# Two graph-transformer layers: masked attention, gated norms, and a SiLU feed-forward

A Trainium2 kernel in raw Bass, and a series of changes to it. Each change is traced through the code, then its result is given.

The kernel runs two attention layers over 128 graphs of 64 nodes, in 32 groups of 256 tokens. In `layer0` a step g handles the attention of group g, the feed-forward of f = g - 1 and the last two norms of e = g - 2; in `layer1` it handles the front of g, the back of b = g - 1 and the final norm of g - 2. TensorE writes PSUM banks (`A`, `B`, `ACC` in `layer0`, `one` and `two` in `layer1`), ScalarE and VectorE empty them, and GpSimd adds rows and takes the inverse roots. Each engine has its own instruction stream and its own loop. Cumulative semaphore counts, mostly `TILES * g + t + 1`, order every write of a shared buffer or bank after the reads before it.

## The inputs

The reference program's inputs, by name, type and shape:

~~~text
x: float32 [128, 64, 384]
adj: float32 [128, 64, 64]
L0_gnn_wq: float32 [384, 384]
L0_gnn_bq: float32 [384]
L0_gnn_wk: float32 [384, 384]
L0_gnn_bk: float32 [384]
L0_gnn_wv: float32 [384, 384]
L0_gnn_bv: float32 [384]
L0_gnn_wo: float32 [384, 384]
L0_gnn_bo: float32 [384]
L0_gnn_w1: float32 [384, 1536]
L0_gnn_b1: float32 [1536]
L0_gnn_w2: float32 [1536, 384]
L0_gnn_b2: float32 [384]
L0_gnn_alpha1: float32 [384]
L0_gnn_gamma1: float32 [384]
L0_gnn_alpha2: float32 [384]
L0_gnn_gamma2: float32 [384]
L1_gnn_Wq: float32 [384, 384]
L1_gnn_Wk: float32 [384, 384]
L1_gnn_Wv: float32 [384, 384]
L1_gnn_bv: float32 [384]
L1_gnn_Wo: float32 [384, 384]
L1_gnn_bo: float32 [384]
~~~

## The kernel

This version passes the check below. Parts that the changes do not touch are left out, as marked.

~~~python
from contextlib import ExitStack
import concourse.bass as bass
from concourse import mybir
F32 = mybir.dt.float32
F32R = mybir.dt.float32r
ALU = mybir.AluOpType
ACT = mybir.ActivationFunctionType
AX_X = mybir.AxisListType.X
P = 128
GRAPHS, NODES, D = 128, 64, 384
TOKENS = GRAPHS * NODES
TILES = 2
GROUP = TILES * P
GB = GROUP // NODES
NG = TOKENS // GROUP
KT = D // P
H0, H1 = 8, 12
DH0, DH1 = D // H0, D // H1
F = 1536
FC = F // P
FP = FC // 2
RING = 3
EPS_RMS, EPS_LN = 1e-6, 1e-5
ROOT = float(D) ** -0.5
# ... lines 25 to 36 left out
def wait(eng, sem, value):
    if not isinstance(value, int) or value > 0:
        eng.wait_ge(sem, value)
def layer0(nc, x, xT, adj, w, w_next, x2, shared):
    VW = DH0 + 1
    VE = H0 // 2 * VW
    with ExitStack() as ctx:
        def sb(name, shape, dt=F32):
            return ctx.enter_context(nc.sbuf_tensor(name, shape, dt))
        def sem(name):
            return ctx.enter_context(nc.semaphore(name))
        bank = [ctx.enter_context(nc.psum_tensor(f"a_bank{i}", [P, 512], F32)) for i in range(8)]
        A, B, ACC = bank[0:3], bank[3:6], bank[6:8]
        wide = {"wq": D, "wk": D, "wv": 2 * VE, "wo": D, "w1": F, "w2": D}
        tall = {n: FC if n == "w2" else KT for n in wide}
        W = {n: [sb(f"a_{n}_{s}", [P, tall[n], wide[n]], F32R) for s in ("hi", "lo")] for n in ("w1", "w2")}
# ... lines 53 to 71 left out
        STAGE_AT = sum(n for name, n in sizes[:[name for name, _ in sizes].index("q")])
# ... lines 73 to 113 left out
        SLOT = KT * 2 * shared["VE1"]
# ... lines 115 to 146 left out
        SECOND = (range(0, 8), range(8, 16), range(16, len(second)))
        N_CONST = 7 + len(rows) + 4
# ... lines 149 to 236 left out
        def _(pe):
# ... lines 238 to 241 left out
            def qk(g):
                wait(pe, xt_lo, g + 1)
                for u in range(3):
                    if isinstance(g, int) and g == 0:
                        pe.wait_ge(w_lo, 1 if u == 0 else 2)
                    if isinstance(g, int) and g == 1:
                        pe.wait_ge(*((q_done, u + 1) if u < 2 else (k_done, 1)))
                    elif not isinstance(g, int) or g > 1:
                        pe.wait_ge(silu_done, FP * (g - 1) - 2 + u)
# ... lines 251 to 257 left out
                    r.then_inc(qk_mm, 1)
            def values(g, t, ffn):
                if isinstance(g, int) and g == 0:
                    pe.wait_ge(w_lo, 3)
                if t == 0:
                    wait(pe, ctxt_lo, TILES * g)
                elif ffn:
                    pe.wait_ge(x1t_lo, TILES * (g - 1) + 1)
                out = B[2 if t == 0 else 0]
                for k in range(KT):
                    r = mm3(out[:, 0:2 * VE], [xt[j][:, k, t * P:(t + 1) * P] for j in range(2)],
                            [W["wv"][j][:, k, :] for j in range(2)], k == 0, k == KT - 1)
                r.then_inc(v_mm, 1)
            def scores(g, t, ffn):
                if t == 0:
                    pe.wait_ge(q_done, 2 * (g + 1))
                    pe.wait_ge(k_done, g + 1)
                    if ffn:
# ... lines 276 to 283 left out
                        r = pe.matmul(out[64 * s:64 * s + 64, h * NODES:(h + b1_ - b0) * NODES],
                                      q[:, k, n * NODES:(n + 1) * NODES],
                                      k_blocks[:, n, b0:b1_, :].rearrange("p b n -> p (b n)"),
                                      start=k == 0, stop=k == KT - 1, skip_group_check=True)
                r.then_inc(s_mm, 1)
            def turn_p(g, t):
                if isinstance(g, int) and g == 0:
                    pe.wait_ge(const_loaded, 16 * N_CONST)
                pe.wait_ge(exp_done, TILES * g + t + 1)
                if t == 0:
                    pe.wait_ge(v_done, TILES * g + 2)
                for h in range(H0 // 2):
                    r = pe.transpose(B[2 * t][:, h * P:(h + 1) * P], prob[:, t, h * P:(h + 1) * P], ident[:])
                r.then_inc(pt_mm, 1)
            def pv(g, t):
                pe.wait_ge(pt_done, TILES * g + t + 1)
                pe.wait_ge(v_swapped[t], 32 * (g + 1))
                pe.wait_ge(v_kept, TILES * g + t + 1)
                if t == 0:
                    pe.wait_ge(biased, TILES * g + 1)
                out = B[1 - t]
                for h in range(H0 // 2):
                    for s in range(2):
                        n = TILES * t + s
                        vv = v_pairs[:, n, :].rearrange("p (r h c) -> p h r c", r=2, h=H0 // 2)[:, h]
                        r = pe.matmul(out[64 * s:64 * s + 64, h * 2 * VW:(h + 1) * 2 * VW].rearrange("p (r c) -> p r c", r=2),
                                      pt[:, t, h * P + 64 * s:h * P + 64 * s + 64], vv, start=True, stop=True,
                                      skip_group_check=True)
                r.then_inc(pv_mm, 1)
            def turn_ctx(g, t):
                pe.wait_ge(ctx_done, TILES * g + t + 1)
                if t == 1:
                    pe.wait_ge(pt_done, TILES * g + 2)
                for k in range(KT):
                    r = pe.transpose(B[1 + t][:, k * P:(k + 1) * P], ctxt[:, t, k * P:(k + 1) * P], ident[:])
                r.then_inc(ct_mm, 1)
# ... lines 320 to 334 left out
            def ffn1(f, p, att):
                if isinstance(f, int) and f == 0 and p == 0:
                    pe.wait_ge(second_lo, len(second))
                if p == 0:
                    pe.wait_ge(x1t_lo, TILES * (f + 1))
                if p < 3 and att:
                    pe.wait_ge(*((q_done, 2 * (f + 1) + p + 1) if p < 2 else (k_done, f + 2)))
                else:
                    pe.wait_ge(silu_done, FP * f + p - 2)
                for s in range(2):
                    m = 2 * p + s
                    for k in range(KT):
                        r = mm3(A[p % 3][:, s * GROUP:(s + 1) * GROUP],
                                [W["w1"][j][:, k, m * P:(m + 1) * P] for j in range(2)],
                                [x1_t[j][:, k, :] for j in range(2)], k == 0, k == KT - 1)
                r.then_inc(f1_mm, 1)
            def ffn2(f, p):
                pe.wait_ge(hid_lo, FP * f + p + 1)
                if p == 0:
                    wait(pe, y2_done, TILES * f)
                for s in range(2):
                    for t in range(TILES):
                        c = s * GROUP + t * P
                        r = mm3(ACC[t][:, 0:D], [hid[j][:, p % RING, c:c + P] for j in range(2)],
                                [W["w2"][j][:, 2 * p + s, :] for j in range(2)],
                                p == 0 and s == 0, p == FP - 1 and s == 1)
                r.then_inc(f2_mm, 1)
            def step(g, att=True, ffn=True, more=True):
# ... lines 363 to 372 left out
                    ffn1(f, 0, att)
                    ffn1(f, 1, att)
                if att:
                    for t in range(TILES):
                        scores(g, t, ffn)
                if ffn:
                    ffn1(f, 2, att)
                    ffn2(f, 0)
                    ffn2(f, 1)
                if att:
                    turn_p(g, 0)
                if ffn:
                    ffn1(f, 3, att)
                if att:
                    pv(g, 0)
                    turn_p(g, 1)
                if ffn:
                    ffn2(f, 2)
                if att:
                    pv(g, 1)
                if ffn:
                    ffn1(f, 4, att)
                    ffn2(f, 3)
                if att:
                    for t in range(TILES):
                        turn_ctx(g, t)
# ... lines 399 to 413 left out
        def _(act):
# ... lines 415 to 424 left out
            def take_q(g):
                wait(act, s_mm, TILES * g)
                act.wait_ge(qk_mm, 3 * g + 1)
                for m in range(2):
                    r = act.activation(q[:, m, :], A[0][:, m * GROUP:(m + 1) * GROUP], ACT.Identity, bias=bq[:, m:m + 1])
                r.then_inc(q_done, 1)
                act.wait_ge(qk_mm, 3 * g + 2)
                act.activation(q[:, 2, :], A[1][:, 0:GROUP], ACT.Identity, bias=bq[:, 2:3])
                for b in range(*SPAN0[0][:2]):
                    r = act.activation(k_blocks[:, :, b, :], A[1][:, GROUP:2 * GROUP].rearrange("p (g n) -> p g n", g=GB),
                                       ACT.Identity, bias=kbias[:, b:b + 1], scale=mask[:, b:b + 1])
                r.then_inc(q_done, 1)
            def keep_v(g, t):
                a, b = TILES * t, TILES * t + 1
                act.wait_ge(v_done, TILES * g + t + 1)
                act.activation(v_pairs[0:64, a, 0:VE], v_nat[0:64, t, 0:VE], ACT.Copy)
                act.activation(v_pairs[64:P, b, VE:2 * VE], v_nat[64:P, t, VE:2 * VE], ACT.Copy).then_inc(v_kept, 1)
            def x1t_high(f, t):
                act.wait_ge(x1t_mm, TILES * f + t + 1)
                wait(act, f1_mm, FP * f)
                act.activation(x1_t[0][:, :, t * P:(t + 1) * P], B[t][:, 0:D].rearrange("p (k n) -> p k n", k=KT),
                               ACT.Copy).then_inc(x1t_hi, 1)
            def hidden(f, p):
                act.wait_ge(f1_mm, FP * f + p + 1)
                wait(act, hid_lo, FP * f + p - 1)
                for s in range(2):
                    m = 2 * p + s
                    r = act.activation(silu[:, p % 2, s * GROUP:(s + 1) * GROUP], A[p % 3][:, s * GROUP:(s + 1) * GROUP],
                                       ACT.Silu, bias=b1[:, m:m + 1])
                r.then_inc(silu_done, 1)
                act.wait_ge(silu_done, FP * f + p + 1)
                wait(act, f2_mm, FP * f + p + 1 - RING)
                act.activation(hid[0][:, p % RING, :], silu[:, p % 2, :], ACT.Copy).then_inc(hid_hi, 1)
            def exp(g, t):
                act.wait_ge(shifted, TILES * g + t + 1)
                act.activation(prob[:, t, :], prob[:, t, :], ACT.Exp).then_inc(exp_done, 1)
            def take_pt(g, t):
                act.wait_ge(pt_mm, TILES * g + t + 1)
                wait(act, pv_mm, TILES * (g - 1) + t + 1)
                act.activation(pt[:, t, :], B[2 * t][:, :], ACT.Copy).then_inc(pt_done, 1)
            def ctxt_high(g, t):
                act.wait_ge(ct_mm, TILES * g + t + 1)
                wait(act, o_mm, TILES * (g - 1) + t + 1)
                act.activation(ctx_t[0][:, t, :], B[1 + t][:, 0:D], ACT.Copy).then_inc(ctxt_hi, 1)
            def square(src, done, out, result, n, t, junk, bias=0.0):
                act.wait_ge(done, n)
                act.activation(junk, src[:, t, :], ACT.Square, bias=bias, scale=ROOT, accum_out=out[:, t:t + 1]).then_inc(result, 1)
            high(first[0], first_loaded[0], w_hi)
            split_x(0)
# ... lines 474 to 478 left out
            def step(g, att=True, ffn=True, late=True, more=True):
                f, e = g - 1, g - 2
                fresh = att and not ffn
                if att:
                    take_q(g)
                if ffn:
                    for t in range(TILES):
                        x1t_high(f, t)
                    hidden(f, 0)
                if att:
                    for t in range(TILES):
                        keep_v(g, t)
                if ffn:
                    hidden(f, 1)
                    hidden(f, 2)
                if late:
                    for t in range(TILES):
                        square(z, mean_done, ssq3, sq3_done, 2 * (e + 1), t, ctxt[:, t, :], bias=nmean_c[:, t:t + 1])
                if fresh:
                    for i in SECOND[0]:
                        second_high(i)
                if att:
                    for t in range(TILES):
                        exp(g, t)
                    for t in range(TILES):
                        take_pt(g, t)
                if ffn:
                    hidden(f, 3)
                    hidden(f, 4)
                if att and more:
                    split_x(g + 1)
# ... lines 510 to 537 left out
        def _(dve):
# ... lines 539 to 567 left out
            def take_v(g, t):
                dve.wait_ge(v_mm, TILES * g + t + 1)
                wait(dve, v_swapped[t], 32 * g)
                wait(dve, v_kept, TILES * (g - 1) + t + 1)
                wait(dve, pv_mm, TILES * (g - 1) + t + 1)
                dve.tensor_tensor(v_nat[:, t, :], B[2 if t == 0 else 0][:, 0:2 * VE],
                                  bv[:].rearrange("p r h c -> p (r h c)"), ALU.add).then_inc(v_done, 1)
            def hidden_low(f, p):
                dve.wait_ge(hid_hi, FP * f + p + 1)
                dve.tensor_tensor(hid[1][:, p % RING, :], silu[:, p % 2, :], hid[0][:, p % RING, :].bitcast(F32),
                                  ALU.subtract).then_inc(hid_lo, 1)
            def soften(g, t):
                s = prob[:, t, :].rearrange("p (h n) -> p h n", h=H0)
                dve.wait_ge(s_mm, TILES * g + t + 1)
                if t == 0:
                    dve.wait_ge(adj_loaded, 16 * (g + 1))
                wait(dve, pt_mm, TILES * (g - 1) + t + 1)
                dve.scalar_tensor_tensor(out=s, in0=B[1 + t][:, :].rearrange("p (h n) -> p h n", h=H0), scalar=SCALE0,
                                         in1=adj_in[:, t, :].unsqueeze(1).broadcast_to([P, H0, NODES]),
                                         op0=ALU.mult, op1=ALU.add).then_inc(biased, 1)
                dve.wait_ge(biased, TILES * g + t + 1)
                dve.tensor_reduce(smax[:, t, :], s, AX_X, ALU.max).then_inc(maxed, 1)
                dve.wait_ge(maxed, TILES * g + t + 1)
                dve.tensor_tensor(s, s, smax[:, t, :].unsqueeze(2).broadcast_to([P, H0, NODES]),
                                  ALU.subtract).then_inc(shifted, 1)
            def take_ctx(g, t):
                o = B[1 - t][:, 0:2 * VE].rearrange("p (h c) -> p h c", c=VW)
                dve.wait_ge(pv_mm, TILES * g + t + 1)
                dve.reciprocal(rden[:, t, :], o[:, :, DH0]).then_inc(rden_done, 1)
                dve.wait_ge(rden_done, TILES * g + t + 1)
                wait(dve, ct_mm, TILES * (g - 1) + t + 1)
                dve.tensor_tensor(ctxt[:, t, :].rearrange("p (h c) -> p h c", h=H0), o[:, :, 0:DH0],
                                  rden[:, t, :].unsqueeze(2).broadcast_to([P, H0, DH0]), ALU.mult).then_inc(ctx_done, 1)
            def ctxt_low(g, t):
                dve.wait_ge(ctxt_hi, TILES * g + t + 1)
                dve.tensor_tensor(ctx_t[1][:, t, :], B[1 + t][:, 0:D], ctx_t[0][:, t, :].bitcast(F32),
                                  ALU.subtract).then_inc(ctxt_lo, 1)
# ... lines 605 to 615 left out
            def take_y2(f, t):
# ... lines 617 to 620 left out
                dve.tensor_tensor(z[:, t, :], ACC[t][:, 0:D], x1_b2[:, t, :], ALU.add).then_inc(y2_done, 1)
            def rms_norm(e):
                dve.wait_ge(rstd2_done, e + 1)
                for t in range(TILES):
                    dve.scalar_tensor_tensor(out=z[:, t, :], in0=z[:, t, :], scalar=rstd2[:, t:t + 1],
                                             in1=rows["alpha2"][:], op0=ALU.mult, op1=ALU.mult).then_inc(z_scaled, 1)
                dve.wait_ge(xres_done, e + 1)
                for t in range(TILES):
                    dve.wait_ge(z_scaled, TILES * e + t + 1)
                    dve.scalar_tensor_tensor(out=z[:, t, :], in0=z[:, t, :], scalar=1.0, in1=x_res[:, t, :], op0=ALU.mult,
                                             op1=ALU.add, accum_out=zsum[:, t:t + 1]).then_inc(z_done, 1)
                dve.wait_ge(z_done, TILES * (e + 1))
                dve.tensor_scalar(nmean[:], zsum[:], -1.0 / D, None, ALU.mult).then_inc(mean_done, 1)
                dve.tensor_scalar(nmean_c[:], zsum[:], -ROOT / D, None, ALU.mult).then_inc(mean_done, 1)
            def layer_norm(e):
                dve.wait_ge(rstd3_done, e + 1)
                for t in range(TILES):
                    dve.tensor_scalar(z[:, t, :], z[:, t, :], nmean[:, t:t + 1], rstd3[:, t:t + 1],
                                      ALU.add, ALU.mult).then_inc(x2_done, 1)
# ... lines 640 to 650 left out
            def step(g, att=True, ffn=True, late=True, more=True):
# ... lines 652 to 658 left out
                    for t in range(TILES):
                        take_v(g, t)
                elif ffn:
                    dve.wait_ge(o_mm, TILES * NG)
                    dve.memset(stage(third[2]), 0.0).then_inc(third_set, 1)
                if late:
                    rms_norm(e)
                if ffn:
                    hidden_low(f, 0)
                    hidden_low(f, 1)
                if fresh:
                    for i in SECOND[0]:
                        split_second(i)
                if att:
                    for t in range(TILES):
                        soften(g, t)
                if ffn:
                    hidden_low(f, 2)
                if late:
                    layer_norm(e)
                if att:
                    take_ctx(g, 0)
                if ffn:
                    hidden_low(f, 3)
                if att:
                    take_ctx(g, 1)
                if ffn:
                    hidden_low(f, 4)
                if att and more:
                    split_x(g + 1)
                if fresh:
                    for i in SECOND[1]:
# ... lines 691 to 704 left out
                elif ffn:
                    for i in range(4):
                        low(third[i], third_hi, i + 1, third_lo)
                if ffn:
                    for t in range(TILES):
                        take_y2(f, t)
            step(0, ffn=False, late=False)
            step(1, late=False)
            with dve.Fori(2, NG - 1) as g:
                step(g)
            step(NG - 1, more=False)
            step(NG, att=False)
            step(NG + 1, att=False, ffn=False)
        @block.gpsimd
        def _(pool):
            pool.memset(half[:], -0.5).then_inc(half_set, 1)
            pool.memset(eps_rms[:], EPS_RMS).then_inc(half_set, 1)
            pool.memset(eps_ln[:], EPS_LN).then_inc(half_set, 1)
            pool.wait_ge(half_set, 3)
            pool.wait_ge(const_loaded, 16 * N_CONST)
            def add_row(tensor, row, t):
                return pool.tensor_tensor(tensor[:, t, :], tensor[:, t, :], rows[row][:], ALU.add)
            def bias_x(g):
                pool.wait_ge(x_loaded, 16 * (g + 1))
                for t in range(TILES):
                    r = add_row(x_bo, "bo", t)
                r.then_inc(xbo_done, 1)
            def bias_res(e):
                pool.wait_ge(res_loaded, 16 * (e + 1))
                for t in range(TILES):
                    r = add_row(x_res, "gamma2", t)
                r.then_inc(xres_done, 1)
            def root(g, mean_sq, ready, ms, ms_done, eps, out, done):
                pool.wait_ge(ready, TILES * (g + 1))
                pool.tensor_tensor(ms[:], mean_sq[:], eps[:], ALU.add).then_inc(ms_done, 1)
                pool.wait_ge(ms_done, g + 1)
                pool.tensor_tensor(out[:], ms[:], half[:], ALU.pow).then_inc(done, 1)
            def step(g, att=True, ffn=True, late=True, more=True):
                f, e = g - 1, g - 2
                if late:
                    root(e, ssq2, sq2_done, ms2, ms2_done, eps_rms, rstd2, rstd2_done)
                    bias_res(e)
                if att:
                    bias_x(g)
                if late:
                    root(e, ssq3, sq3_done, ms3, ms3_done, eps_ln, rstd3, rstd3_done)
                if att:
                    root(g, ssq1, sq1_done, ms1, ms1_done, eps_rms, rstd1, rstd1_done)
                    for t in range(TILES):
                        pool.wait_ge(x1_scaled, TILES * g + t + 1)
                        add_row(x1, "gamma1", t).then_inc(x1_done, 1)
                    for t in range(TILES):
                        pool.wait_ge(x1_done, TILES * g + t + 1)
                        wait(pool, y2_done, TILES * (g - 1) + t + 1)
                        pool.tensor_tensor(x1_b2[:, t, :], x1[:, t, :], rows["b2"][:], ALU.add).then_inc(x1b2_done, 1)
            step(0, ffn=False, late=False)
            step(1, late=False)
            with pool.Fori(2, NG - 1) as g:
# ... lines 763 to 766 left out
def layer1(nc, x2, adj, out, shared):
    VW = DH1 + 1
    VE = H1 // 2 * VW
    S = H1 * NODES
    with ExitStack() as ctx:
        def sb(name, shape, dt=F32):
            return ctx.enter_context(nc.sbuf_tensor(name, shape, dt))
        def sem(name):
            return ctx.enter_context(nc.semaphore(name))
        one = [ctx.enter_context(nc.psum_tensor(f"b_bank{i}", [P, 512], F32)) for i in range(4)]
        two = [ctx.enter_context(nc.psum_tensor(f"b_banks{i}", [P, 1024], F32)) for i in range(2)]
        W = {n: shared["W"][n.lower()] for n in ("Wq", "Wk", "Wv", "Wo")}
# ... lines 779 to 781 left out
        x_in, res, y = sb("b_x", [P, TILES, D]), sb("b_res", [P, TILES, D]), sb("b_y", [P, TILES, D])
        adj_in, bias = sb("b_adj", [P, TILES, NODES]), sb("b_bias", [P, TILES, NODES])
        xt = [sb(f"b_xt_{s}", [P, KT, GROUP], F32R) for s in ("hi", "lo")]
        q = sb("b_q", [P, KT, GROUP])
        k_blocks = sb("b_k_blocks", [P, GB, NB1, NODES])
        v_nat, v_pairs = sb("b_v_nat", [P, TILES, 2 * VE]), sb("b_v_pairs", [P, GB, 2 * VE])
        prob, pt = sb("b_p", [P, TILES, S]), sb("b_pt", [P, TILES, S])
        ctxt = sb("b_ctx", [P, TILES, D])
        ctx_t = [sb(f"b_ctxt_{s}", [P, TILES, D], F32R) for s in ("hi", "lo")]
        smax, samax, rden = (sb(f"b_{n}", [P, TILES, H1]) for n in ("smax", "samax", "rden"))
        ysum, nmean, nmean_c, ssq = (sb(f"b_{n}", [P, TILES]) for n in ("ysum", "nmean", "nmean_c", "ssq"))
        var, rstd = sb("b_var", [P, TILES]), sb("b_rstd", [P, TILES])
        pairs_zeroed = sem("b_pairs_zeroed")
# ... lines 795 to 809 left out
        def _(sp):
# ... lines 811 to 828 left out
            load_adj(0)
            def step(g, front=True, back=True, late=True, more=True):
                if front and more:
                    load_x(g + 1)
                if late:
                    store(g - 2)
                if back:
                    load_res(g - 1)
                if front:
                    for t in range(TILES):
                        swap_v(g, t)
                    if more:
                        load_adj(g + 1)
# ... lines 842 to 850 left out
        def _(pe):
            def mm3(out, lhs, rhs, first, last):
                for n, (a, b) in enumerate(((0, 0), (1, 0), (0, 1))):
                    r = pe.matmul(out, lhs[a], rhs[b], start=first and n == 0, stop=last and n == 2)
                return r
            def turn_x(g, t):
                pe.wait_ge(x_loaded, 16 * (g + 1))
                wait(pe, k_done, g)
                for k in range(KT):
                    r = pe.transpose(one[1 + t][:, k * P:(k + 1) * P], x_in[:, t, k * P:(k + 1) * P], ident[:])
                r.then_inc(xt_mm, 1)
            def qk(g):
                pe.wait_ge(xt_lo, TILES * (g + 1))
                wait(pe, ctxt_lo, TILES * (g - 1))
                for u in range(3):
# ... lines 866 to 872 left out
                    r.then_inc(qk_mm, 1)
            def values(g, t):
                if t == 0:
                    wait(pe, y_done, TILES * (g - 1))
                else:
                    pe.wait_ge(q_done, 2 * g + 1)
                out = one[3 if t == 0 else 0]
                for k in range(KT):
                    r = mm3(out[:, 0:2 * VE], [xt[j][:, k, t * P:(t + 1) * P] for j in range(2)],
                            [W["Wv"][j][:, k, :] for j in range(2)], k == 0, k == KT - 1)
                r.then_inc(v_mm, 1)
            def scores(g, t, back):
                pe.wait_ge(q_done, 2 * (g + 1))
                pe.wait_ge(k_done, g + 1)
                if back:
                    pe.wait_ge(pt_done, TILES * (g - 1) + t + 1)
                for k in range(KT):
                    b0, b1_, h = SPAN1[k]
                    for s in range(2):
                        n = TILES * t + s
                        r = pe.matmul(two[t][64 * s:64 * s + 64, h * NODES:(h + b1_ - b0) * NODES],
                                      q[:, k, n * NODES:(n + 1) * NODES],
                                      k_blocks[:, n, b0:b1_, :].rearrange("p b n -> p (b n)"),
                                      start=True, stop=True, skip_group_check=True)
                r.then_inc(s_mm, 1)
            def turn_p(g, t):
                pe.wait_ge(exp_done, TILES * g + t + 1)
                if t == 0:
                    wait(pe, y_done, TILES * g)
                for h in range(H1 // 2):
                    r = pe.transpose(two[t][:, h * P:(h + 1) * P], prob[:, t, h * P:(h + 1) * P], ident[:])
                r.then_inc(pt_mm, 1)
            def pv(g, t, front):
                pe.wait_ge(pt_done, TILES * g + t + 1)
                pe.wait_ge(v_swapped[t], 32 * (g + 1))
                pe.wait_ge(v_kept, TILES * g + t + 1)
                if front:
                    pe.wait_ge(*((q_done, 2 * (g + 2)) if t == 0 else (k_done, g + 2)))
                for s in range(2):
                    for h in range(H1 // 2):
                        n = TILES * t + s
                        vv = v_pairs[:, n, :].rearrange("p (r h c) -> p h r c", r=2, h=H1 // 2)[:, h]
                        r = pe.matmul(one[1 + t][64 * s:64 * s + 64, h * 2 * VW:(h + 1) * 2 * VW].rearrange("p (r c) -> p r c", r=2),
                                      pt[:, t, h * P + 64 * s:h * P + 64 * s + 64], vv, start=True, stop=True,
                                      skip_group_check=True)
                r.then_inc(pv_mm, 1)
            def turn_ctx(g, t, front):
                pe.wait_ge(ctx_done, TILES * g + t + 1)
                if front:
                    pe.wait_ge(v_done, TILES * (g + 1) + t + 1)
                for k in range(KT):
                    r = pe.transpose(one[3 if t == 0 else 0][:, k * P:(k + 1) * P], ctxt[:, t, k * P:(k + 1) * P], ident[:])
                r.then_inc(ct_mm, 1)
            def attn_out(g, t, front):
                pe.wait_ge(ctxt_lo, TILES * g + t + 1)
                if t == 1 and front:
                    pe.wait_ge(biased, TILES * (g + 1) + 1)
                o = one[3] if t == 0 else two[0]
                for k in range(KT):
# ... lines 932 to 936 left out
            def step(g, front=True, back=True, more=True):
                b = g - 1
                if front:
                    qk(g)
                if back:
                    for t in range(TILES):
                        turn_p(b, t)
                for t in range(TILES):
                    if front:
                        values(g, t)
                    if back:
                        pv(b, t, front)
                for t in range(TILES):
                    if back:
                        turn_ctx(b, t, front)
                    if front:
                        scores(g, t, back)
                if front and more:
                    for t in range(TILES):
                        if back:
                            pe.wait_ge(ctx_done, TILES * b + t + 1)
                        turn_x(g + 1, t)
                if back:
                    for t in range(TILES):
                        attn_out(b, t, front)
            step(0, back=False)
            step(1)
            with pe.Fori(2, NG - 1) as g:
                step(g)
# ... lines 966 to 968 left out
        def _(act):
            act.wait_ge(pairs_zeroed, 1)
            def xt_high(g, t):
                act.wait_ge(xt_mm, TILES * g + t + 1)
                wait(act, v_mm, TILES * g)
                act.activation(xt[0][:, :, t * P:(t + 1) * P], one[1 + t][:, 0:D].rearrange("p (k n) -> p k n", k=KT),
                               ACT.Copy).then_inc(xt_hi, 1)
            def take_q(g):
                wait(act, s_mm, TILES * g)
                act.wait_ge(qk_mm, 3 * g + 1)
                act.activation(q[:, 0:2, :].rearrange("p k n -> p (k n)"), one[0][:], ACT.Copy).then_inc(q_done, 1)
                act.wait_ge(qk_mm, 3 * g + 2)
                act.activation(q[:, 2, :], one[1][:, 0:GROUP], ACT.Copy)
                for b in range(*SPAN1[0][:2]):
                    r = act.activation(k_blocks[:, :, b, :], one[1][:, GROUP:2 * GROUP].rearrange("p (g n) -> p g n", g=GB),
                                       ACT.Copy, scale=mask[:, b:b + 1])
                r.then_inc(q_done, 1)
            def keep_v(g, t):
                a, b = TILES * t, TILES * t + 1
                act.wait_ge(v_done, TILES * g + t + 1)
                act.activation(v_pairs[0:64, a, 0:VE], v_nat[0:64, t, 0:VE], ACT.Copy)
                act.activation(v_pairs[64:P, b, VE:2 * VE], v_nat[64:P, t, VE:2 * VE], ACT.Copy).then_inc(v_kept, 1)
            def exp(g, t):
                act.wait_ge(shifted, TILES * g + t + 1)
                act.activation(prob[:, t, :], prob[:, t, :], ACT.Exp).then_inc(exp_done, 1)
            def take_pt(g, t):
                act.wait_ge(pt_mm, TILES * g + t + 1)
                wait(act, pv_mm, TILES * (g - 1) + t + 1)
                act.activation(pt[:, t, :], two[t][:, 0:S], ACT.Copy).then_inc(pt_done, 1)
            def ctxt_high(g, t):
                act.wait_ge(ct_mm, TILES * g + t + 1)
                wait(act, o_mm, TILES * (g - 1) + t + 1)
                act.activation(ctx_t[0][:, t, :], one[3 if t == 0 else 0][:, 0:D], ACT.Copy).then_inc(ctxt_hi, 1)
            def square(g, t):
                act.wait_ge(mean_done, 2 * (g + 1))
                act.activation(ctxt[:, t, :], y[:, t, :], ACT.Square, bias=nmean_c[:, t:t + 1], scale=ROOT,
                               accum_out=ssq[:, t:t + 1]).then_inc(sq_done, 1)
            for t in range(TILES):
                xt_high(0, t)
            def step(g, front=True, back=True, more=True):
                b = g - 1
                if back:
                    exp(b, 1)
                if front:
                    take_q(g)
                if back:
                    for t in range(TILES):
                        take_pt(b, t)
                if front:
                    for t in range(TILES):
                        keep_v(g, t)
                if back:
                    for t in range(TILES):
                        ctxt_high(b, t)
                if front and more:
                    for t in range(TILES):
                        xt_high(g + 1, t)
                if front:
                    exp(g, 0)
                if back:
                    for t in range(TILES):
                        square(b, t)
            step(0, back=False)
            step(1)
            with act.Fori(2, NG - 1) as g:
# ... lines 1034 to 1037 left out
        def _(dve):
            dve.memset(v_pairs[:], 0.0).then_inc(pairs_zeroed, 1)
            def xt_low(g, t):
                dve.wait_ge(xt_hi, TILES * g + t + 1)
                hi, lo = (xt[j][:, :, t * P:(t + 1) * P] for j in range(2))
                dve.tensor_tensor(lo, one[1 + t][:, 0:D].rearrange("p (k n) -> p k n", k=KT), hi.bitcast(F32),
                                  ALU.subtract).then_inc(xt_lo, 1)
            def take_k(g):
# ... lines 1046 to 1052 left out
                r.then_inc(k_done, 1)
            def take_v(g, t):
                dve.wait_ge(v_mm, TILES * g + t + 1)
                wait(dve, v_swapped[t], 32 * g)
                wait(dve, v_kept, TILES * (g - 1) + t + 1)
                wait(dve, pv_mm, TILES * (g - 1) + t + 1)
                dve.tensor_tensor(v_nat[:, t, :], one[3 if t == 0 else 0][:, 0:2 * VE],
                                  bv[:].rearrange("p r h c -> p (r h c)"), ALU.add).then_inc(v_done, 1)
            def soften(g, t):
                s = prob[:, t, :].rearrange("p (h n) -> p h n", h=H1)
                dve.wait_ge(s_mm, TILES * g + t + 1)
                if t == 0:
                    dve.wait_ge(bias_done, g + 1)
                wait(dve, pt_mm, TILES * (g - 1) + t + 1)
                dve.scalar_tensor_tensor(out=s, in0=two[t][:, 0:S].rearrange("p (h n) -> p h n", h=H1), scalar=SCALE1,
                                         in1=bias[:, t, :].unsqueeze(1).broadcast_to([P, H1, NODES]),
                                         op0=ALU.mult, op1=ALU.add).then_inc(biased, 1)
                dve.wait_ge(biased, TILES * g + t + 1)
                dve.tensor_reduce(smax[:, t, :], s, AX_X, ALU.max).then_inc(maxed, 1)
                wait(dve, rden_masked, TILES * (g - 1) + t + 1)
                dve.tensor_reduce(samax[:, t, :], s, AX_X, ALU.max, apply_absolute_value=True).then_inc(magnitude, 1)
            def take_ctx(g, t):
                o = one[1 + t][:, 0:2 * VE].rearrange("p (h c) -> p h c", c=VW)
                dve.wait_ge(pv_mm, TILES * g + t + 1)
                dve.reciprocal(rden[:, t, :], o[:, :, DH1]).then_inc(rden_done, 1)
                dve.wait_ge(rden_done, TILES * g + t + 1)
                dve.wait_ge(magnitude, TILES * g + t + 1)
                dve.scalar_tensor_tensor(out=rden[:, t, :], in0=samax[:, t, :], scalar=0.0, in1=rden[:, t, :],
                                         op0=ALU.is_gt, op1=ALU.mult).then_inc(rden_masked, 1)
                dve.wait_ge(rden_masked, TILES * g + t + 1)
                wait(dve, ct_mm, TILES * (g - 1) + t + 1)
                dve.tensor_tensor(ctxt[:, t, :].rearrange("p (h c) -> p h c", h=H1), o[:, :, 0:DH1],
                                  rden[:, t, :].unsqueeze(2).broadcast_to([P, H1, DH1]), ALU.mult).then_inc(ctx_done, 1)
            def ctxt_low(g, t):
                dve.wait_ge(ctxt_hi, TILES * g + t + 1)
                dve.tensor_tensor(ctx_t[1][:, t, :], one[3 if t == 0 else 0][:, 0:D], ctx_t[0][:, t, :].bitcast(F32),
                                  ALU.subtract).then_inc(ctxt_lo, 1)
            def finish(g):
# ... lines 1091 to 1097 left out
                dve.wait_ge(y_done, TILES * (g + 1))
                dve.tensor_scalar(nmean[:], ysum[:], -1.0 / D, None, ALU.mult).then_inc(mean_done, 1)
                dve.tensor_scalar(nmean_c[:], ysum[:], -ROOT / D, None, ALU.mult).then_inc(mean_done, 1)
            def norm(g):
                dve.wait_ge(rstd_done, g + 1)
# ... lines 1103 to 1107 left out
            def step(g, front=True, back=True, late=True, more=True):
                b = g - 1
                if front:
                    take_k(g)
                if late:
                    norm(g - 2)
                for t in range(TILES):
                    if front:
                        take_v(g, t)
                    if back:
                        take_ctx(b, t)
                if back:
                    ctxt_low(b, 0)
                if front:
                    soften(g, 0)
                if back:
                    ctxt_low(b, 1)
                if front and more:
                    for t in range(TILES):
                        xt_low(g + 1, t)
                if front:
                    soften(g, 1)
                if back:
                    finish(b)
            step(0, back=False, late=False)
            step(1, late=False)
            with dve.Fori(2, NG - 1) as g:
                step(g)
# ... lines 1136 to 1139 left out
        def _(pool):
            pool.memset(half[:], -0.5).then_inc(half_set, 1)
            pool.memset(eps_ln[:], EPS_LN).then_inc(half_set, 1)
            pool.wait_ge(half_set, 2)
            def double_adj(g):
                pool.wait_ge(adj_loaded, 16 * (g + 1))
                wait(pool, biased, TILES * g)
                pool.tensor_tensor(bias[:], adj_in[:], adj_in[:], ALU.add).then_inc(bias_done, 1)
            def bias_res(g):
                pool.wait_ge(res_loaded, 16 * (g + 1))
                for t in range(TILES):
                    r = pool.tensor_tensor(res[:, t, :], res[:, t, :], bo[:], ALU.add)
                r.then_inc(res_done, 1)
            def shift(g, t):
                s = prob[:, t, :].rearrange("p (h n) -> p h n", h=H1)
                pool.wait_ge(maxed, TILES * g + t + 1)
                pool.wait_ge(magnitude, TILES * g + t + 1)
                pool.tensor_tensor(s, s, smax[:, t, :].unsqueeze(2).broadcast_to([P, H1, NODES]),
                                   ALU.subtract).then_inc(shifted, 1)
            def root(g):
                pool.wait_ge(sq_done, TILES * (g + 1))
                pool.tensor_tensor(var[:], ssq[:], eps_ln[:], ALU.add).then_inc(var_done, 1)
                pool.wait_ge(var_done, g + 1)
                pool.tensor_tensor(rstd[:], var[:], half[:], ALU.pow).then_inc(rstd_done, 1)
            def step(g, front=True, back=True, more=True):
                if front:
                    double_adj(g)
                if back:
                    bias_res(g - 1)
                if front:
                    for t in range(TILES):
                        shift(g, t)
                if back:
                    root(g - 1)
# ... lines 1174 to 1179 left out
def program(nc, a, out):
    x2 = nc.dram_tensor("x2", (TOKENS, D), F32).ap()
# ... lines 1182 to 1190 left out
    with ExitStack() as ctx:
        def sb(name, shape, dt=F32):
            return ctx.enter_context(nc.sbuf_tensor(name, shape, dt))
# ... lines 1194 to 1199 left out
def kernel(**inputs):
# ... lines 1201 to 1224 left out
    for name, value in host.items():
        arrays[f"in_{name}"] = value
        args[name] = nc.dram_tensor(f"in_{name}", value.shape, F32, kind="ExternalInput").ap()
    out = nc.dram_tensor("out", (TOKENS, D), F32, kind="ExternalOutput").ap()
# ... lines 1229 to 1232 left out
~~~

## The check

Each version is built for the chip and then run in the instruction-level simulator with its race detector on. The run must end, and the outputs must be finite and agree with the reference within bounds. A version can fail by a data race (a PSUM bank conflict among them), a semaphore race, a deadlock, NaN or inf, wrong values, a read of memory that it has not written, or a refusal by the build. The simulator fills memory that was never written with NaN and refuses most reads of bytes that still belong to an earlier tile.

## Change 1, to the kernel above

This one passes the check and is taken as given; a later change starts from it.

~~~diff
--- before.py
+++ after.py
@@ -287,6 +287,8 @@
                                       start=k == 0, stop=k == KT - 1, skip_group_check=True)
                 r.then_inc(s_mm, 1)
             def turn_p(g, t):
+                if t == 1:
+                    pe.wait_ge(biased, TILES * (g + 1))
                 if isinstance(g, int) and g == 0:
                     pe.wait_ge(const_loaded, 16 * N_CONST)
                 pe.wait_ge(exp_done, TILES * g + t + 1)
@@ -297,6 +299,8 @@
                 r.then_inc(pt_mm, 1)
             def pv(g, t):
                 pe.wait_ge(pt_done, TILES * g + t + 1)
+                if t == 1:
+                    pe.wait_ge(pt_done, TILES * g + 1)
                 pe.wait_ge(v_swapped[t], 32 * (g + 1))
                 pe.wait_ge(v_kept, TILES * g + t + 1)
                 if t == 0:
@@ -376,20 +380,18 @@
                     for t in range(TILES):
                         scores(g, t, ffn)
                 if ffn:
+                    ffn2(f, 0)
                     ffn1(f, 2, att)
-                    ffn2(f, 0)
                     ffn2(f, 1)
-                if att:
-                    turn_p(g, 0)
-                if ffn:
                     ffn1(f, 3, att)
                 if att:
-                    pv(g, 0)
-                    turn_p(g, 1)
+                    for t in range(TILES):
+                        turn_p(g, t)
                 if ffn:
                     ffn2(f, 2)
                 if att:
-                    pv(g, 1)
+                    for t in range(TILES):
+                        pv(g, t)
                 if ffn:
                     ffn1(f, 4, att)
                     ffn2(f, 3)
@@ -484,22 +486,25 @@
                 if ffn:
                     for t in range(TILES):
                         x1t_high(f, t)
+                if late:
+                    for t in range(TILES):
+                        square(z, mean_done, ssq3, sq3_done, 2 * (e + 1), t, ctxt[:, t, :], bias=nmean_c[:, t:t + 1])
+                if ffn:
                     hidden(f, 0)
                 if att:
                     for t in range(TILES):
                         keep_v(g, t)
                 if ffn:
                     hidden(f, 1)
-                    hidden(f, 2)
-                if late:
-                    for t in range(TILES):
-                        square(z, mean_done, ssq3, sq3_done, 2 * (e + 1), t, ctxt[:, t, :], bias=nmean_c[:, t:t + 1])
                 if fresh:
                     for i in SECOND[0]:
                         second_high(i)
                 if att:
                     for t in range(TILES):
                         exp(g, t)
+                if ffn:
+                    hidden(f, 2)
+                if att:
                     for t in range(TILES):
                         take_pt(g, t)
                 if ffn:
@@ -662,7 +667,7 @@
                     dve.wait_ge(o_mm, TILES * NG)
                     dve.memset(stage(third[2]), 0.0).then_inc(third_set, 1)
                 if late:
-                    rms_norm(e)
+                    layer_norm(e)
                 if ffn:
                     hidden_low(f, 0)
                     hidden_low(f, 1)
@@ -674,14 +679,11 @@
                         soften(g, t)
                 if ffn:
                     hidden_low(f, 2)
-                if late:
-                    layer_norm(e)
-                if att:
-                    take_ctx(g, 0)
                 if ffn:
                     hidden_low(f, 3)
                 if att:
-                    take_ctx(g, 1)
+                    for t in range(TILES):
+                        take_ctx(g, t)
                 if ffn:
                     hidden_low(f, 4)
                 if att and more:
@@ -708,6 +710,7 @@
                 if ffn:
                     for t in range(TILES):
                         take_y2(f, t)
+                    rms_norm(f)
             step(0, ffn=False, late=False)
             step(1, late=False)
             with dve.Fori(2, NG - 1) as g:
~~~

## Change 2, on top of change 1

This one passes the check and is taken as given; some later changes start from it.

~~~diff
--- before.py
+++ after.py
@@ -287,8 +287,6 @@
                                       start=k == 0, stop=k == KT - 1, skip_group_check=True)
                 r.then_inc(s_mm, 1)
             def turn_p(g, t):
-                if t == 1:
-                    pe.wait_ge(biased, TILES * (g + 1))
                 if isinstance(g, int) and g == 0:
                     pe.wait_ge(const_loaded, 16 * N_CONST)
                 pe.wait_ge(exp_done, TILES * g + t + 1)
@@ -299,8 +297,6 @@
                 r.then_inc(pt_mm, 1)
             def pv(g, t):
                 pe.wait_ge(pt_done, TILES * g + t + 1)
-                if t == 1:
-                    pe.wait_ge(pt_done, TILES * g + 1)
                 pe.wait_ge(v_swapped[t], 32 * (g + 1))
                 pe.wait_ge(v_kept, TILES * g + t + 1)
                 if t == 0:
@@ -745,17 +741,19 @@
             def step(g, att=True, ffn=True, late=True, more=True):
                 f, e = g - 1, g - 2
                 if late:
-                    root(e, ssq2, sq2_done, ms2, ms2_done, eps_rms, rstd2, rstd2_done)
-                    bias_res(e)
+                    root(e, ssq3, sq3_done, ms3, ms3_done, eps_ln, rstd3, rstd3_done)
+                if ffn:
+                    bias_res(f)
                 if att:
                     bias_x(g)
-                if late:
-                    root(e, ssq3, sq3_done, ms3, ms3_done, eps_ln, rstd3, rstd3_done)
                 if att:
                     root(g, ssq1, sq1_done, ms1, ms1_done, eps_rms, rstd1, rstd1_done)
                     for t in range(TILES):
                         pool.wait_ge(x1_scaled, TILES * g + t + 1)
                         add_row(x1, "gamma1", t).then_inc(x1_done, 1)
+                if ffn:
+                    root(f, ssq2, sq2_done, ms2, ms2_done, eps_rms, rstd2, rstd2_done)
+                if att:
                     for t in range(TILES):
                         pool.wait_ge(x1_done, TILES * g + t + 1)
                         wait(pool, y2_done, TILES * (g - 1) + t + 1)
@@ -858,6 +856,7 @@
                 return r
             def turn_x(g, t):
                 pe.wait_ge(x_loaded, 16 * (g + 1))
+                wait(pe, q_done, 2 * g)
                 wait(pe, k_done, g)
                 for k in range(KT):
                     r = pe.transpose(one[1 + t][:, k * P:(k + 1) * P], x_in[:, t, k * P:(k + 1) * P], ident[:])
@@ -1010,8 +1009,6 @@
                 xt_high(0, t)
             def step(g, front=True, back=True, more=True):
                 b = g - 1
-                if back:
-                    exp(b, 1)
                 if front:
                     take_q(g)
                 if back:
@@ -1021,13 +1018,15 @@
                     for t in range(TILES):
                         keep_v(g, t)
                 if back:
-                    for t in range(TILES):
-                        ctxt_high(b, t)
+                    ctxt_high(b, 0)
                 if front and more:
                     for t in range(TILES):
                         xt_high(g + 1, t)
+                if back:
+                    ctxt_high(b, 1)
                 if front:
-                    exp(g, 0)
+                    for t in range(TILES):
+                        exp(g, t)
                 if back:
                     for t in range(TILES):
                         square(b, t)
@@ -1114,22 +1113,23 @@
                     take_k(g)
                 if late:
                     norm(g - 2)
-                for t in range(TILES):
-                    if front:
-                        take_v(g, t)
-                    if back:
+                if front:
+                    take_v(g, 0)
+                if back:
+                    for t in range(TILES):
                         take_ctx(b, t)
+                if front:
+                    take_v(g, 1)
                 if back:
                     ctxt_low(b, 0)
+                if front and more:
+                    for t in range(TILES):
+                        xt_low(g + 1, t)
+                if back:
+                    ctxt_low(b, 1)
                 if front:
-                    soften(g, 0)
-                if back:
-                    ctxt_low(b, 1)
-                if front and more:
-                    for t in range(TILES):
-                        xt_low(g + 1, t)
-                if front:
-                    soften(g, 1)
+                    for t in range(TILES):
+                        soften(g, t)
                 if back:
                     finish(b)
             step(0, back=False, late=False)
~~~

## Change 3, to the kernel above

~~~diff
--- before.py
+++ after.py
@@ -287,6 +287,8 @@
                                       start=k == 0, stop=k == KT - 1, skip_group_check=True)
                 r.then_inc(s_mm, 1)
             def turn_p(g, t):
+                if t == 1:
+                    pe.wait_ge(biased, TILES * (g + 1))
                 if isinstance(g, int) and g == 0:
                     pe.wait_ge(const_loaded, 16 * N_CONST)
                 pe.wait_ge(exp_done, TILES * g + t + 1)
@@ -297,6 +299,8 @@
                 r.then_inc(pt_mm, 1)
             def pv(g, t):
                 pe.wait_ge(pt_done, TILES * g + t + 1)
+                if t == 1:
+                    pe.wait_ge(pt_done, TILES * g + 1)
                 pe.wait_ge(v_swapped[t], 32 * (g + 1))
                 pe.wait_ge(v_kept, TILES * g + t + 1)
                 if t == 0:
@@ -484,6 +488,10 @@
                 if ffn:
                     for t in range(TILES):
                         x1t_high(f, t)
+                if late:
+                    for t in range(TILES):
+                        square(z, mean_done, ssq3, sq3_done, 2 * (e + 1), t, ctxt[:, t, :], bias=nmean_c[:, t:t + 1])
+                if ffn:
                     hidden(f, 0)
                 if att:
                     for t in range(TILES):
~~~

In `layer0` this adds a `biased` wait to `turn_p`, a `pt_done` wait to `pv`, and a loop of `square` calls into `ssq3` ahead of `hidden(f, 0)`. Two things are to be checked: whether `mean_done` can reach its count before `hidden(f, 0)` is issued, and whether the increments of `sq3_done` per step match the `TILES * (g + 1)` that `root` waits for.

`rms_norm(e)` raises `mean_done` twice, to 2(e + 1). It stands before `hidden_low(f, 0)` on VectorE, and `take_v(g, t)` ahead of it needs `v_kept` at 2(g - 1) + t + 1, from the step before. The count therefore does not depend on `hidden(f, 0)`.

The old `square` loop behind `hidden(f, 2)` stays, so a late step has four squares and adds 4 to `sq3_done`. In step 2, e = 0, `root` waits for `TILES * (g + 1)` = 2, which the first pair supplies, and `pool.tensor_tensor(ms[:], mean_sq[:], eps[:], ALU.add)` reads `ssq3`.

ScalarE goes on to the second pair, whose `accum_out` writes `ssq3` again. Its wait, `mean_done` at 2, is already met, and `rms_norm(0)` behind it reaches back only to `bias_res(0)`, which GpSimd runs before that read. The latest `hid_lo` count waited for in between comes from `hidden_low(f, 0)`, ahead of `layer_norm(e)`, the Vector call that waits for `rstd3_done`. The write is not ordered after the read. In step 3 `root` would also find its 4 already counted, one step later.

Verdict: it fails with a data race.

Result: the version failed with a data race.

~~~text
RaceCondition: Single-core race (core 0)
WRITE(a_ssq3) without proper synchronization with prior op READ(a_ssq3) which is Pool instruction #31, but this WRITE is only synchronized with Pool instructions through #28.
Prior Instruction I-2822 :  PL TensorTensor wait:S[sq3_done]>=R[Pool_tmp_2803] out=[dt.float32@a_ms3_set:[[2, 128], [1, 2]]] in=[dt.float32@a_ssq3_set:[[2, 128], [1, 2]], dt.float32@a_eps_ln_set:[[2, 128], [1, 2]]] op=AluOpType.add  update:S[ms3_done]++1
Current Instruction I-2005 : ACT Activation wait:S[mean_done]>=R[Activation_tmp_1945] out=[dt.float32@a_work_set+10032:[[14128, 128], [1, 384]], dt.float32@a_ssq3_set:[[2, 128], [1, 1]]] in=[dt.float32@a_work_set+13360:[[14128, 128], [1, 384]], dt.float32@a_nmean_c_set:[[2, 128], [1, 1]], 0.05103103630798288, 0] func=ActivationFunctionType.Square  update:S[sq3_done]++1
~~~

## Change 4, on top of change 2

~~~diff
--- before.py
+++ after.py
@@ -856,7 +856,6 @@
                 return r
             def turn_x(g, t):
                 pe.wait_ge(x_loaded, 16 * (g + 1))
-                wait(pe, q_done, 2 * g)
                 wait(pe, k_done, g)
                 for k in range(KT):
                     r = pe.transpose(one[1 + t][:, k * P:(k + 1) * P], x_in[:, t, k * P:(k + 1) * P], ident[:])
@@ -943,21 +942,25 @@
                 if back:
                     for t in range(TILES):
                         turn_p(b, t)
-                for t in range(TILES):
-                    if front:
-                        values(g, t)
-                    if back:
+                if front:
+                    values(g, 0)
+                if back:
+                    for t in range(TILES):
                         pv(b, t, front)
-                for t in range(TILES):
-                    if back:
-                        turn_ctx(b, t, front)
-                    if front:
-                        scores(g, t, back)
+                if front:
+                    values(g, 1)
+                if back:
+                    turn_ctx(b, 0, front)
                 if front and more:
                     for t in range(TILES):
                         if back:
                             pe.wait_ge(ctx_done, TILES * b + t + 1)
                         turn_x(g + 1, t)
+                if back:
+                    turn_ctx(b, 1, front)
+                if front:
+                    for t in range(TILES):
+                        scores(g, t, back)
                 if back:
                     for t in range(TILES):
                         attn_out(b, t, front)
~~~

In `layer1` this removes the `q_done` wait from `turn_x` and reorders the TensorE step so that `turn_x` precedes `turn_ctx(b, 1)` and `scores`. Two things are to be checked: whether in every step, the first included, `take_q` has finished reading `one[1]` before `turn_x` writes it, and whether `one[0]` is free when `turn_ctx(b, 1)` writes it.

`take_q(g)` reads `one[1]` in its second half: columns 0 to 255 into `q[:, 2, :]`, columns 256 to 511 into `k_blocks`. Only then does `q_done` reach 2g + 2. In a step with `back`, `pv(b, 0, front)` stands ahead of `turn_x` and waits for that count.

Step 0 has `back=False`. TensorE runs `qk(0)`, `values(0, 0)`, `values(0, 1)`, then `turn_x(1, 0)`, with `scores` now behind. `values(0, 1)` waits for `q_done` at 1, which ScalarE raises after reading `one[0]`. `turn_x(1, 0)` waits for `x_loaded` at 32 and `k_done` at 1, a load and the Vector's `take_k`. None of these counts ScalarE's reads of `one[1]`, whose columns 0 to 383 the transposes overwrite. The Trainium skill's page "PSUM — Partial Sum Buffer" calls two engines on one bank and quadrant at once a collision; here the columns overlap too, so group 0 can lose data.

`one[0]` holds up: `turn_ctx(b, 1)` waits for `v_done` at 2g + 2, when `take_v(g, 1)` has read it. `turn_x` in step 0 remains unordered.

Verdict: it fails with a data race.

Result: the version failed with a data race.

~~~text
PsumBankConflict: PSUM bank conflict (core 0): PE WRITE(b_bank1) and the earlier Activation READ(b_bank1) both use PSUM bank 1, partitions 0-31, and nothing orders them: the earlier instruction is Activation instruction #1413 and engine PE is only synchronized with Activation instructions through #1408. Two engines may not access one 2048-byte PSUM bank within the same 32-partition quadrant at the same time, reads included and whether or not their bytes overlap (here partitions 0-127 on Activation and 0-127 on PE): the bank is one single-ported RAM per partition and the hardware does not arbitrate. On trn2 the NEFF runs to completion and NRT reports TRAINIUM_NC_ERROR_TYPE_PSUM_COLLISION (NRT_EXEC_COMPLETED_WITH_ERR, code 1004), a colliding read can return corrupted data and a colliding Activation or DVE write is mostly dropped; measured for every pairing of a PE write, an Activation read or write and a DVE read or write in one block, clean across quadrants and across banks. Order the two with a semaphore wait, or put them on different banks. (neuron-cc's scheduler fences such pairs, in a pass concourse does not run; Tile serializes the accesses to each PSUM bank.)
[cut]
~~~

## Change 5, on top of change 2

~~~diff
--- before.py
+++ after.py
@@ -786,7 +786,7 @@
         q = sb("b_q", [P, KT, GROUP])
         k_blocks = sb("b_k_blocks", [P, GB, NB1, NODES])
         v_nat, v_pairs = sb("b_v_nat", [P, TILES, 2 * VE]), sb("b_v_pairs", [P, GB, 2 * VE])
-        prob, pt = sb("b_p", [P, TILES, S]), sb("b_pt", [P, TILES, S])
+        score, prob, pt = (sb(f"b_{n}", [P, TILES, S]) for n in ("score", "p", "pt"))
         ctxt = sb("b_ctx", [P, TILES, D])
         ctx_t = [sb(f"b_ctxt_{s}", [P, TILES, D], F32R) for s in ("hi", "lo")]
         smax, samax, rden = (sb(f"b_{n}", [P, TILES, H1]) for n in ("smax", "samax", "rden"))
@@ -943,21 +943,25 @@
                 if back:
                     for t in range(TILES):
                         turn_p(b, t)
-                for t in range(TILES):
-                    if front:
-                        values(g, t)
-                    if back:
+                if front:
+                    values(g, 0)
+                if back:
+                    for t in range(TILES):
                         pv(b, t, front)
-                for t in range(TILES):
-                    if back:
-                        turn_ctx(b, t, front)
-                    if front:
-                        scores(g, t, back)
+                if front:
+                    values(g, 1)
+                if back:
+                    turn_ctx(b, 0, front)
                 if front and more:
                     for t in range(TILES):
                         if back:
                             pe.wait_ge(ctx_done, TILES * b + t + 1)
                         turn_x(g + 1, t)
+                if back:
+                    turn_ctx(b, 1, front)
+                if front:
+                    for t in range(TILES):
+                        scores(g, t, back)
                 if back:
                     for t in range(TILES):
                         attn_out(b, t, front)
@@ -1061,11 +1065,11 @@
                 dve.tensor_tensor(v_nat[:, t, :], one[3 if t == 0 else 0][:, 0:2 * VE],
                                   bv[:].rearrange("p r h c -> p (r h c)"), ALU.add).then_inc(v_done, 1)
             def soften(g, t):
-                s = prob[:, t, :].rearrange("p (h n) -> p h n", h=H1)
+                s = score[:, t, :].rearrange("p (h n) -> p h n", h=H1)
                 dve.wait_ge(s_mm, TILES * g + t + 1)
                 if t == 0:
                     dve.wait_ge(bias_done, g + 1)
-                wait(dve, pt_mm, TILES * (g - 1) + t + 1)
+                wait(dve, shifted, TILES * (g - 1) + t + 1)
                 dve.scalar_tensor_tensor(out=s, in0=two[t][:, 0:S].rearrange("p (h n) -> p h n", h=H1), scalar=SCALE1,
                                          in1=bias[:, t, :].unsqueeze(1).broadcast_to([P, H1, NODES]),
                                          op0=ALU.mult, op1=ALU.add).then_inc(biased, 1)
@@ -1154,10 +1158,10 @@
                     r = pool.tensor_tensor(res[:, t, :], res[:, t, :], bo[:], ALU.add)
                 r.then_inc(res_done, 1)
             def shift(g, t):
-                s = prob[:, t, :].rearrange("p (h n) -> p h n", h=H1)
+                s, p = (b[:, t, :].rearrange("p (h n) -> p h n", h=H1) for b in (score, prob))
                 pool.wait_ge(maxed, TILES * g + t + 1)
-                pool.wait_ge(magnitude, TILES * g + t + 1)
-                pool.tensor_tensor(s, s, smax[:, t, :].unsqueeze(2).broadcast_to([P, H1, NODES]),
+                wait(pool, pt_mm, TILES * (g - 1) + t + 1)
+                pool.tensor_tensor(p, s, smax[:, t, :].unsqueeze(2).broadcast_to([P, H1, NODES]),
                                    ALU.subtract).then_inc(shifted, 1)
             def root(g):
                 pool.wait_ge(sq_done, TILES * (g + 1))
~~~

In `layer1` this gives the scores a separate `score` buffer, changes the waits of `soften` and `shift` to match, and moves `turn_x` ahead of `scores` on TensorE. Two things are to be checked: whether `shifted` and `pt_mm` protect `score`, `smax` and `prob` until their readers finish, and whether `one[1]` and `one[2]` are free when `turn_x` writes them.

`soften(g, t)` overwrites `score` and `smax` after `shifted` reaches 2(g - 1) + t + 1, so `shift(g - 1, t)` has read both. `shift(g, t)` waits for `maxed` at 2g + t + 1; that reduction itself follows a wait on `biased`, so `score` is complete. Dropping `magnitude` is harmless, since the `samax` reduction and `shift` both only read `score`, and `take_ctx(g, t)`, ahead of `soften(g + 1, t)` on VectorE, waits for `magnitude` at 2g + t + 1 before `score` is overwritten. `shift` writes `prob` once `pt_mm` is 2(g - 1) + t + 1, after `turn_p(g - 1, t)` read it. For g = 0 the added counts are at most 0 and are skipped, with no earlier reader.

`qk(g)` fills `one[1]` and `one[2]`; `turn_x(g + 1, t)` waits for `q_done` at 2g + 2 and `k_done` at g + 1, raised when `take_q(g)` and `take_k(g)` end. With `back`, `pv(b, t)` has since used `one[1 + t]`, and `pe.wait_ge(ctx_done, TILES * b + t + 1)` covers the read in `take_ctx(b, t)`. Both `take_ctx` calls precede `soften` on VectorE, so moving `turn_x` ahead of `scores` creates no circle. In step 0 the first two waits suffice.

Verdict: it passes the check.

Result: the version passed the check.
